# A change to a kernel

A Trainium2 kernel in raw Bass. Each change is traced through the code before it is run; then its result is given, and at the end why.

## The inputs

From the reference program:

~~~python
kernel_name = 'mk_xattn_seq_d4_seqx_r8_53e653'
~~~

The reference program's inputs, by name, type and shape:

~~~text
x: float32 [32, 64, 256]
ctx_2048: float32 [32, 64, 256]
mask_Bx1xSxS2_ff0: float32 [32, 1, 64, 64]
mask_BxS2_ik0: int32 [32, 64]
L0_xattn_Wn: float32 [64, 64]
L0_xattn_bn: float32 [64]
L0_xattn_Wm: float32 [64, 64]
L0_xattn_bm: float32 [64]
L0_xattn_Wl: float32 [64, 64]
L0_xattn_bl: float32 [64]
L0_xattn_Wo: float32 [64, 64]
L0_xattn_bo: float32 [64]
L1_xattn_ln1_scale: float32 [256]
L1_xattn_ln1_offset: float32 [256]
L1_xattn_wq1: float32 [256, 2048]
L1_xattn_bq1: float32 [2048]
L1_xattn_wk1: float32 [256, 2048]
L1_xattn_bk1: float32 [2048]
L1_xattn_wv1: float32 [256, 2048]
L1_xattn_bv1: float32 [2048]
L1_xattn_wo1: float32 [2048, 256]
L1_xattn_bo1: float32 [256]
L1_xattn_bias_k1: float32 [1, 1, 16, 128]
L1_xattn_bias_v1: float32 [1, 1, 16, 128]
L1_xattn_ln2_scale: float32 [256]
L1_xattn_ln2_offset: float32 [256]
L1_xattn_wq2: float32 [256, 2048]
L1_xattn_bq2: float32 [2048]
L1_xattn_wk2: float32 [256, 2048]
L1_xattn_bk2: float32 [2048]
L1_xattn_wv2: float32 [256, 2048]
L1_xattn_bv2: float32 [2048]
L1_xattn_wo2: float32 [2048, 256]
L1_xattn_bo2: float32 [256]
L1_xattn_bias_k2: float32 [1, 1, 16, 128]
L1_xattn_bias_v2: float32 [1, 1, 16, 128]
L1_xattn_ln_mlp_scale: float32 [256]
L1_xattn_ln_mlp_offset: float32 [256]
L1_xattn_w_fc1: float32 [256, 1024]
L1_xattn_b_fc1: float32 [1024]
L1_xattn_w_fc2: float32 [1024, 256]
L1_xattn_b_fc2: float32 [256]
L2_xattn_Wq: float32 [256, 256]
L2_xattn_bq: float32 [256]
L2_xattn_Wk: float32 [256, 64]
L2_xattn_bk: float32 [64]
L2_xattn_Wv: float32 [256, 64]
L2_xattn_bv: float32 [64]
L2_xattn_Wo: float32 [256, 256]
L2_xattn_bo: float32 [256]
L2_xattn_gamma: float32 [256]
L2_xattn_beta: float32 [256]
L3_xattn_q_w: float32 [256, 256]
L3_xattn_q_b: float32 [256]
L3_xattn_kv_w: float32 [256, 512]
L3_xattn_kv_b: float32 [512]
L3_xattn_out_w: float32 [256, 256]
L3_xattn_out_b: float32 [256]
L3_xattn_postnorm_w: float32 [256]
L3_xattn_mlp_w1: float32 [256, 1024]
L3_xattn_mlp_b1: float32 [1024]
L3_xattn_mlp_w2: float32 [1024, 256]
L3_xattn_mlp_b2: float32 [256]
~~~

## The kernel

This version passes the check below. Parts that the changes do not touch are left out, as marked.

~~~python
import concourse.bass as bass
from concourse import mybir
from contextlib import ExitStack
import numpy as np
F32 = mybir.dt.float32
F32R = mybir.dt.float32r
I32 = mybir.dt.int32
ALU = mybir.AluOpType
ACT = mybir.ActivationFunctionType
X_AXIS = mybir.AxisListType.X
B, T, D = 32, 64, 256
P = 128
PAIRS = B * T // P
KT = D // P
TOK = B * T
BLK = 512
NBLK = TOK // BLK
PPB = BLK // P
H1, K1 = 16, 128
HG = 4
NG = H1 // HG
FF = 1024
FT = FF // P
# ... lines 24 to 38 left out
    def sb(self, name, shape, dt=F32):
        return self.stack.enter_context(self.nc.sbuf_tensor(f"{self.tag}_{name}", shape, dt))
# ... lines 41 to 48 left out
    def ps(self, name, shape=(P, 512)):
        size, at = int(np.prod(shape[1:])), self.banks * BANK
        self.banks += -(-size // BANK)
        assert self.banks <= PSUM_BANKS, name
        view = self.psum[0:shape[0], at:at + size]
        dims = " ".join(f"d{n}" for n in range(len(shape) - 1))
        sizes = {f"d{n}": s for n, s in enumerate(shape[1:])}
        return view.rearrange(f"p ({dims}) -> p {dims}", **sizes) if len(shape) > 2 else view
    def sem(self, name):
        self.sems.append(self.stack.enter_context(self.nc.semaphore(f"{self.tag}_{name}")))
        return self.sems[-1]
# ... lines 60 to 74 left out
ROWS = 5 * H1 + 3 * KT + FT
# ... lines 76 to 208 left out
def phase_layer0(nc, A, G, loads):
    with Mem(nc, "l0", G.psum) as m:
        c_fix = [m.sb(f"c_fix{i}", [P, D]) for i in range(2)]
        mix = m.sb("mix", [P, 2, D])
        prob = [m.sb(f"prob{i}", [P, 2, 2, D]) for i in range(2)]
# ... lines 214 to 217 left out
        rsum = m.sb("rsum", [P, 4])
        mix_ps = m.ps("mix_ps", (P, 2, D))
        y_ps = m.ps("y_ps", (P, 2, P))
        s_ps = [m.ps(f"s_ps{i}", (P, 2, D)) for i in range(2)]
        t_ps = [m.ps(f"t_ps{i}", (P, 2, D)) for i in range(2)]
        o_ps = m.ps("o_ps", (P, D))
        c_fixed, mix_psum, mix_done, s_psum = (m.sem(n) for n in ("c_fixed", "mix_psum", "mix_done", "s_psum"))
        max_done, exp_done, rsum_done, prob_done = (m.sem(n) for n in ("max_done", "exp_done", "rsum_done", "prob_done"))
        t_psum, t_act, t_dve = (m.sem(n) for n in ("t_psum", "t_act", "t_dve"))
        y_psum, y_done, o_psum, x_done = (m.sem(n) for n in ("y_psum", "y_done", "o_psum", "x_done"))
# ... lines 228 to 373 left out
def phase_layer1(nc, A, G, w, mlp):
# ... lines 375 to 378 left out
    KP = T + 1
    BR = 2 * H1 + 1
    CHUNKS = HG * PPB
    GROUPS = ((0, 6), (6, 12), (12, 16))
    stage_qk, stage_vo, normed, raw = w.stage_qk, w.stage_vo, w.normed, w.raw
    q_scale = float(K1) ** -0.5
    with Mem(nc, "att", G.psum) as m:
        q_sb = G.q_sb
        v_sb = m.sb("v_sb", [P, PPB, HG * K1])
        pt = m.sb("pt", [P, HG, 2, 2, 2, T])
# ... lines 389 to 392 left out
        soft = m.sb("soft", [P, CHUNKS, KP])
        prob = m.sb("prob", [P, CHUNKS, T])
        rmax, rsum, rinv = (m.sb(n, [P, CHUNKS]) for n in ("rmax", "rsum", "rinv"))
# ... lines 396 to 401 left out
        s_ps = [s_bank[n][:, 0:(b - a) * KP].rearrange("p (c k) -> p c k", k=KP) for n, (a, b) in enumerate(GROUPS)]
        c_ps = m.ps("c_ps", (P, 2, HG, P))
        o_full = m.ps("o_ps")
        v_ps = [q_ps, k_ps]
        o_ps = [o_full[:, 0:D], c_ps[:, 1, 0:2, :].rearrange("p h n -> p (h n)")]
        bt_ps = o_full[0:BR, :]
        f_ps = s_bank[0:KT]
        t_ps = [s_bank[n][:, :].rearrange("p (h a n) -> p h a n", h=2, a=2) for n in range(2)]
# ... lines 410 to 414 left out
        q_psum, k_psum, v_psum, s_psum, c_psum, o_psum, bt_psum, t_psum = (m.sem(n) for n in
# ... lines 416 to 419 left out
        max_done, shifted, exp_done, sum_done, inv_done, prob_ready = (m.sem(n) for n in
# ... lines 421 to 442 left out
        with nc.Block() as block:
# ... lines 444 to 473 left out
            def _(pool):
# ... lines 475 to 509 left out
                def low_features(blk):
                    cols = slice(blk % NBLK * BLK, (blk % NBLK + 1) * BLK)
# ... lines 512 to 544 left out
            def _(pe):
# ... lines 546 to 581 left out
                def queries_keys(j, h):
                    g, b = divmod(j, NBLK)
                    cols = slice(b * BLK, (b + 1) * BLK)
# ... lines 585 to 599 left out
                def values(j, pp):
                    pe.wait_ge(wv_ready, j // NBLK + 1)
                    for p in (2 * pp, 2 * pp + 1):
# ... lines 603 to 606 left out
                        cols = slice((j % NBLK * PPB + p) * P, (j % NBLK * PPB + p + 1) * P)
# ... lines 608 to 613 left out
                def context(j, pp):
                    if pp == 0:
                        if j == NI - 1:
                            pe.wait_ge(pt_copied, 4)
                        else:
                            pe.wait_ge(pt_ready, j + 1)
                        for copied in v_ready:
                            pe.wait_ge(copied, 2 * j + 2)
                        if j:
                            pe.wait_ge(x_added, PPB * j)
                    for p in (2 * pp, 2 * pp + 1):
                        if pp:
                            pe.wait_ge(ot_ready, PPB * j + p - 1)
                        for h in range(HG):
                            mm = pe.matmul(c_ps[:, p % 2, h, :], v_sb[:, p, h * K1:(h + 1) * K1],
                                           pt[:, h, pp, p % 2, :, :].rearrange("p u t -> p (u t)"), start=True, stop=True)
                        mm.then_inc(c_psum, 1)
                def outputs(j):
                    last = last_group(j)
                    pe.wait_ge(ot_ready, PPB * (j + 1))
                    pe.wait_ge(wo_ready, j // NBLK + 1)
                    if last:
                        pe.wait_ge(bt_done, 2 * bias_index(j) + 2)
                        pe.wait_ge(bvo_in, 64 * NG * (layer_of(j) + 1))
                    for p in range(PPB):
                        if j or p >= 2:
                            pe.wait_ge(x_added, PPB * j + p - 1)
                        for h in range(HG):
                            for t, (a, b) in enumerate(split_products(ot_hi[:, p, h, :], ot_lo[:, p, h, :],
                                                                      wo_hi[:, h, :], wo_lo[:, h, :])):
                                mm = pe.matmul(o_ps[p % 2], a, b, start=(h == 0 and t == 0),
                                               stop=(not last and h == HG - 1 and t == 2))
                        if last:
                            mm = pe.matmul(o_ps[p % 2], bp_t[:, p // 2, p % 2, :, :].rearrange("p u t -> p (u t)"),
                                           G.bvo[:, layer_of(j), :], start=False, stop=True)
                        mm.then_inc(o_psum, 1)
# ... lines 650 to 697 left out
            def _(act):
# ... lines 699 to 723 left out
                def features(blk):
                    cols = slice(blk % NBLK * BLK, (blk % NBLK + 1) * BLK)
# ... lines 726 to 782 left out
            def _(dve):
# ... lines 784 to 793 left out
                def normalize(j, group):
                    a, b = GROUPS[group]
                    done = len(GROUPS) * j + group + 1
                    dve.wait_ge(exp_done, done)
                    dve.tensor_reduce(rsum[:, a:b], soft[:, a:b, :], X_AXIS, ALU.add).then_inc(sum_done, 1)
                    dve.wait_ge(sum_done, done)
                    dve.reciprocal(rinv[:, a:b], rsum[:, a:b]).then_inc(inv_done, 1)
                    dve.wait_ge(inv_done, done)
                    dve.tensor_tensor(prob[:, a:b, :], soft[:, a:b, 0:T],
                                      rinv[:, a:b].unsqueeze(2).to_broadcast([P, b - a, T]), ALU.mult).then_inc(prob_ready, 1)
# ... lines 804 to 849 left out
                def low_features(blk):
                    cols = slice(blk % NBLK * BLK, (blk % NBLK + 1) * BLK)
# ... lines 852 to 912 left out
def phase_mlp(nc, G, tag, feat_hi, feat_lo, w, b1, func, out):
    LAG, RING = 2, 4
    with Mem(nc, tag, G.psum) as m:
# ... lines 916 to 922 left out
        out_ps = [m.ps(f"out_ps{n}", (P, D)) for n in range(PPB)]
        b2_added, w2_high = m.sem("b2_added"), m.sem("w2_high")
        w2_ready, stored = [m.sem(f"w2_ready{n}") for n in range(2)], m.sem("stored")
        hid_psum, raw_done, hi_done, act_ready, out_psum, x_done = (m.sem(n) for n in
            ("hid_psum", "raw_done", "hi_done", "act_ready", "out_psum", "x_done"))
        with nc.Block() as block:
# ... lines 929 to 944 left out
            def _(pe):
                def up(j, f, first):
# ... lines 947 to 949 left out
                    for k in range(KT):
                        cols = slice(f * P, (f + 1) * P)
# ... lines 952 to 957 left out
                def down(j, f, first):
# ... lines 959 to 961 left out
                    for p in range(PPB):
                        if f == 0 and not first:
                            pe.wait_ge(x_done, PPB * (j - 1) + p + 1)
                        cols = slice(p * P, (p + 1) * P)
# ... lines 966 to 981 left out
            def _(act):
                for raw_w, hi_w, _ in halves:
                    act.activation(hi_w, raw_w, ACT.Copy).then_inc(w2_high, 1)
# ... lines 985 to 995 left out
            def _(dve):
                raw_w, hi_w, lo_w = halves[0]
                dve.wait_ge(w2_high, 1)
                dve.tensor_tensor(lo_w, raw_w, hi_w.bitcast(F32), ALU.subtract).then_inc(w2_ready[0], 1)
                def block_of_tokens(j, first):
                    for f in range(FT):
# ... lines 1002 to 1005 left out
                        dve.tensor_tensor(act_lo[f % RING][:, :], act_raw[f % 2][:, :], act_hi[f % RING][:, :].bitcast(F32),
                                          ALU.subtract).then_inc(act_ready, 1)
                    for p in range(PPB):
# ... lines 1009 to 1011 left out
                        dve.tensor_tensor(x, out_ps[p][:, :], x, ALU.add).then_inc(x_done, 1)
# ... lines 1013 to 1015 left out
def grouped_operands(m, A):
    w = Operands()
    w.wq, w.wkv, w.wo = m.sb("wq2", [P, KT, D]), m.sb("wkv2", [P, KT, 2, 64]), m.sb("wo2", [P, KT, D])
    w.rows, w.o_bias = m.sb("rows2", [4, P]), m.sb("o_bias2", [P, D])
    name = lambda n: A[f"L2_xattn_{n}"]
    q_bias = name("bq").rearrange("(v c g d) -> c g v d", v=8, c=2, g=2)
    w.loads = [(w.rows[c:c + 1, 64 * g:64 * g + 64].rearrange("o (v d) -> o v d", d=8), q_bias[c:c + 1, g]) for c in range(2) for g in range(2)] + \
# ... lines 1023 to 1026 left out
              [(w.wo[64 * g + 8 * v:64 * g + 8 * v + 8, :, :],
                name("Wo")[32 * v:32 * v + 32, :].rearrange("(c g d) n -> g d c n", c=2, g=2)[g]) for v in range(8) for g in range(2)] + \
              [(w.o_bias[:, :], name("bo").rearrange("(o n) -> o n", o=1).partition_broadcast(P))]
    return w
def phase_mlp_grouped_attention(nc, A, G, w, b1, g, loads, loads3):
    LAG, RING = 2, 4
    HD, TILES, ROWS = 8, 4, 32
    HALVES = 2
    LAST = NBLK - 1
    score_scale = float(HD) ** -0.5
    with Mem(nc, "mg", G.psum) as m:
        w1_hi, w1_lo = w.w1_hi, w.w1_lo
        w2_hi, w2_lo = (m.sb(n, [P, FT, D], F32R) for n in ("w2_hi", "w2_lo"))
        halves = [tuple(t[:, f:f + FT // 2, :] for t in (w.w2, w2_hi, w2_lo)) for f in (0, FT // 2)]
# ... lines 1041 to 1078 stand in the diff
            return slice(2 * half, 2 * half + 2)
        with nc.Block() as block:
            @block.sync
            def _(sp):
                for c in range(2):
                    sp.dma_start(mask[T * c:T * c + T, :, :],
# ... lines 1085 to 1087 left out
                load(nc, sp, loads3, late)
            @block.gpsimd
            def _(pool):
                def subtract(p, half):
# ... lines 1092 to 1111 stand in the diff
                        p = n // 2
                        pool.tensor_tensor(G.x_res[:, p, :], G.x_res[:, p, :], w.b2[:, :], ALU.add).then_inc(b2_added, 1)
                    elif n < 2 * KT * NBLK:
# ... lines 1115 to 1129 stand in the diff
                    for n, (a, b) in enumerate(products):
                        mm = pe.matmul(out, a, b, start=(n == 0), stop=(n == len(products) - 1))
                    return mm
                def up(j, f):
# ... lines 1134 to 1142 left out
                def down(j, f):
# ... lines 1144 to 1146 left out
                    for p in range(PPB):
                        bank, at = divmod(p, 2)
                        if f == 0 and j and at == 0:
                            pe.wait_ge(mlp_done, 2 * (j - 1) + bank + 1)
# ... lines 1151 to 1153 left out
                        for t, (a, b) in enumerate(split_products(act_hi[f % RING][:, cols_], act_lo[f % RING][:, cols_],
                                                                  w2_hi[:, f, :], w2_lo[:, f, :])):
                            mm = pe.matmul(out_ps[bank][:, D * at:D * at + D], a, b, start=False,
# ... lines 1157 to 1159 left out
                def turn_features(blk):
                    pe.wait_ge(mlp_done, 2 * blk + 2)
                    if blk:
                        pe.wait_ge(f_moved, KT * blk)
                    for k, bank in enumerate((p_bank, c_bank) if blk < LAST else out_ps):
                        for i in range(PPB):
                            mm = pe.transpose(bank[:, i * P:(i + 1) * P], G.x_res[:, PPB * blk + i, k * P:(k + 1) * P], G.ident[:, :])
                        mm.then_inc(f_psum, 1)
                def project(p):
                    x_new, ctx = (t[:, :, p * P:(p + 1) * P] for t in (feat_f, G.ctx_f))
                    if p == 0:
                        pe.wait_ge(f_moved, KT * LAST)
# ... lines 1172 to 1177 stand in the diff
                    accumulate(v_ps, [(ctx[:, k, :], g.wkv[:, k, 1, :]) for k in range(KT)]).then_inc(p_psum, 1)
                def scores(p):
                    pe.wait_ge(q_done, p + 1)
                    pe.wait_ge(k_done, p + 1)
                    if p:
                        pe.wait_ge(masked, 2 * p)
                    else:
                        pe.wait_ge(raw_done, NBLK * FT)
                    for b in range(2):
                        for i in range(TILES):
                            rows = slice(ROWS * i, ROWS * (i + 1))
                            mm = pe.matmul(s_ps[:, i, :, b, :], q_sb[rows, p % 2, b, :, :].rearrange("p c t -> p (c t)"),
# ... lines 1190 to 1223 stand in the diff
                        up(j, f)
                        if f >= LAG:
                            down(j, f - LAG)
                        if (j, f) == (1, 2):
                            pe.wait_ge(arrived, 16 * len(loads))
                            pe.transpose(cols_ps, g.rows[:, :], G.ident[0:4, 0:4]).then_inc(cols_psum, 1)
                        if (j, f) == (1, 4):
                            pe.wait_ge(bv_done, 1)
                            accumulate(bias_ps, [(bv_wide[:, :], g.wo[:, c, :]) for c in range(2)]).then_inc(bias_psum, 1)
                        if (j, f) == (2, 1):
                            pe.wait_ge(cols_done, 1)
                            pe.wait_ge(bias_done, 1)
# ... lines 1236 to 1242 left out
                            project(0)
                        if (j, f) == (LAST, 6):
                            project(1)
                    if j == LAST:
# ... lines 1247 to 1253 stand in the diff
                    if there(t):
# ... lines 1255 to 1268 stand in the diff
                    if blk == 0:
                        act.wait_ge(joined, KT * NBLK)
                    for k, bank in enumerate((p_bank, c_bank) if blk < LAST else out_ps):
                        act.wait_ge(f_psum, KT * blk + k + 1)
                        act.activation(feat_f[:, k, blk * BLK:(blk + 1) * BLK], bank[:, :], ACT.Copy).then_inc(f_moved, 1)
                def exponent(p, half):
                    act.wait_ge(shifted, 2 * p + half + 1)
                    s = soft[p % 2][half].rearrange("p i v b t -> p (i v b t)")
# ... lines 1277 to 1284 stand in the diff
                        act.wait_ge(s_psum, p - 1)
                    if p >= 4:
                        act.wait_ge(c_psum, p - 3)
                    for c in range(2):
                        a = act.activation(q_sb[:, p % 2, :, c, :], q_ps[:, c, :].rearrange("p (b t) -> p b t", b=2),
# ... lines 1290 to 1305 stand in the diff
                    for f in range(FT):
                        n = FT * j + f
                        act.wait_ge(hid_psum, n + 1)
                        if n >= 2:
# ... lines 1310 to 1312 left out
                            move_features(0)
                        if (j, f) == (2, 4):
                            move_features(1)
                        if (j, f) == (LAST, 2):
# ... lines 1317 to 1323 stand in the diff
                for t in range(1, PAIRS + 3):
                    if there(t - 2):
                        exponent(t - 2, 1)
                    if t >= 2 and there(t):
# ... lines 1328 to 1337 stand in the diff
                        move_turned(t - 2, 1)
            @block.vector
            def _(dve):
                def add_mask(p, half):
# ... lines 1342 to 1348 stand in the diff
                                             mask[:, 2 * p:2 * p + 2, :].rearrange("p b t -> p (b t)").unsqueeze(1)
                                             .to_broadcast([P, 8, P]), ALU.mult, ALU.add).then_inc(masked, 1)
                    dve.wait_ge(masked, 2 * p + half + 1)
# ... lines 1352 to 1365 stand in the diff
                    if p >= 2:
                        dve.wait_ge(s_psum, p - 1)
                    dve.scalar_tensor_tensor(k_bd[:, p % 2, :, :], k_ps.unsqueeze(1).to_broadcast([P, 4, P]), cols[:, 2:3],
# ... lines 1369 to 1374 stand in the diff
                        first = PPB * j + 2 * bank
                        dve.wait_ge(b2_added, first + 2)
                        dve.wait_ge(out_psum, 2 * j + bank + 1)
                        x = G.x_res[:, first:first + 2, :].rearrange("p b d -> p (b d)")
                        dve.tensor_tensor(x, out_ps[bank], x, ALU.add).then_inc(mlp_done, 1)
                def order_weights(k):
                    dve.tensor_copy(wk[:, k, :].rearrange("p (g c) -> p g c", g=2), g.wkv[:, k, 0, :].unsqueeze(1).to_broadcast([P, 2, 64]))
                    return dve.tensor_copy(wq[:, k, :].rearrange("p (g v d) -> p g v d", g=4, v=8),
                                           g.wq[:, k, :].rearrange("p (v g d) -> p g v d", v=8, g=4))
                dve.tensor_tensor(zero[:, :], w.w2[:, 0:2, :].rearrange("p f d -> p (f d)"), w.w2[:, 0:2, :].rearrange("p f d -> p (f d)"),
                                  ALU.subtract).then_inc(zero_made, 1)
                raw_w, hi_w, lo_w = halves[0]
                dve.wait_ge(w2_high, 1)
                dve.tensor_tensor(lo_w, raw_w, hi_w.bitcast(F32), ALU.subtract).then_inc(w2_ready[0], 1)
                for j in range(NBLK):
                    for f in range(FT):
# ... lines 1391 to 1394 left out
                        dve.tensor_tensor(act_lo[f % RING], act_raw[f % 2], act_hi[f % RING].bitcast(F32),
                                          ALU.subtract).then_inc(act_ready, 1)
# ... lines 1397 to 1401 left out
                        if (j, f) == (1, 2):
                            dve.tensor_reduce(folded[:, :], G.ident[:, :].rearrange("p (i r) -> p r i", i=TILES), X_AXIS, ALU.add).then_inc(folded_made, 1)
                            dve.wait_ge(folded_made, 1)
                            dve.tensor_reduce(spread[:, :], folded[:, :].rearrange("p (v d) -> p v d", v=4), X_AXIS, ALU.add).then_inc(spread_made, 1)
                        if (j, f) == (1, 3):
                            dve.wait_ge(cols_psum, 1)
                            dve.tensor_copy(cols[:, :], cols_ps).then_inc(cols_done, 1)
                            dve.wait_ge(cols_done, 1)
                            dve.tensor_copy(bv_wide[:, :], cols[:, 3:4].to_broadcast([P, P])).then_inc(bv_done, 1)
                        if (j, f) == (1, 5):
                            dve.wait_ge(bias_psum, 1)
                            dve.tensor_tensor(g.o_bias[:, :], g.o_bias[:, :], bias_ps, ALU.add).then_inc(bias_done, 1)
                        if (j, f) == (LAST, 4):
                            dve.wait_ge(spread_made, 1)
                            place_keys(0)
                        if (j, f) == (LAST, 6):
                            place_keys(1)
                    if j < LAST:
# ... lines 1420 to 1437 stand in the diff
    name = lambda n: A[f"L3_xattn_{n}"]
    w = Operands()
    w.wkv, w.wq, w.wo, w.affine, w.o_bias, _, _, _, w.mask = G.late
    w.rows, w.mask_t = m.sb("rows3", [12, P]), m.sb("mask_t3", [T, 2 * B], I32)[:, 0:B]
# ... lines 1442 to 1457 left out
def phase_latent_attention(nc, A, G, w, feat_hi, feat_lo, splits):
    NH, HD = 16, 16
    TILES, ROWS = 4, 32
    SPLIT_AT = (4, 9)
    with Mem(nc, "l3", G.psum) as m:
        wk, wv = m.sb("wk", [P, KT, D]), m.sb("wv", [P, KT, D])
        cols, bv_wide = m.sb("cols", [P, 12]), m.sb("bv_wide", [P, KT, P])
        masked, keep = w.mask[:, :].bitcast(F32), m.sb("keep", [P, B])
# ... lines 1466 to 1470 left out
        rmax, lift = m.sb("rmax", [P, TILES, ROWS]), m.sb("lift", [P, 4, P], F32R)
        pt = m.sb("pt", [P, TILES, 2, 2, 2, T])
# ... lines 1473 to 1477 left out
        rinv, ctx_n, ot = m.sb("rinv", [P, NH]), m.sb("ctx_n", [P, NH, HD]), m.sb("ot", [P, 2, P])
        s_ps = m.ps("s_ps", (P, TILES, 2, 2, P))
        k_ps, v_ps, c_bank, q_bank = m.ps("k_ps", (P, 2, 2, P)), m.ps("v_ps", (P, 2, D)), m.ps("c_bank"), m.ps("q_bank")
        c_ps = c_bank[:, 0:NH * (HD + 1)].rearrange("p (h d) -> p h d", h=NH)
        ct_ps = c_bank[:, 0:D].rearrange("p (c n) -> p c n", c=2)
# ... lines 1483 to 1485 left out
        o_ps = k_ps[:, 0, :, :].rearrange("p s n -> p (s n)")
# ... lines 1487 to 1490 left out
        f_psum, f_moved, w_high = m.sem("f_psum"), m.sem("f_moved"), m.sem("w_high")
        spread_made, own_made, diag_made, pick_made, rmax_zero = (m.sem(n) for n in
            ("spread_made", "own_made", "diag_made", "pick_made", "rmax_zero"))
        w_ready, cols_psum, cols_done, bv_done, bias_psum, bias_done, masked_done, keep_done = (m.sem(n) for n in
            ("w_ready", "cols_psum", "cols_done", "bv_done", "bias_psum", "bias_done", "masked_done", "keep_done"))
        gap_step, chosen, ones_done, bias_added = (m.sem(n) for n in ("gap_step", "chosen", "ones_done", "bias_added"))
        q_psum, k_psum, v_psum, q_done, k_done, v_done = (m.sem(n) for n in
            ("q_psum", "k_psum", "v_psum", "q_done", "k_done", "v_done"))
        a_psum, max_done, mt_psum, lift_done, b_psum, exp_done = (m.sem(n) for n in
            ("a_psum", "max_done", "mt_psum", "lift_done", "b_psum", "exp_done"))
        c_psum, inv_done, norm_done, ct_psum, ot_done, o_psum, x_done = (m.sem(n) for n in
            ("c_psum", "inv_done", "norm_done", "ct_psum", "ot_done", "o_psum", "x_done"))
        def there(pair):
            return 0 <= pair < PAIRS
        def batch(b):
            return slice(T * b, T * b + T)
        with nc.Block() as block:
# ... lines 1508 to 1579 left out
            def _(pe):
                def accumulate(out, products):
                    for n, (a, b) in enumerate(products):
                        mm = pe.matmul(out, a, b, start=(n == 0), stop=(n == len(products) - 1))
                    return mm
# ... lines 1585 to 1643 left out
                def context(p):
                    pe.wait_ge(exp_done, 2 * p + 2)
                    pe.wait_ge(v_done, 2 * p + 2)
                    pe.wait_ge(ones_done, p + 1)
                    if p:
                        pe.wait_ge(ot_done, p)
                    for h in range(NH):
                        c, i, h2 = h // 8, h % 8 // 2, h % 2
                        for b in range(2):
                            mm = pe.matmul(c_ps[batch(b), h, :], pt[:, i, b, c, h2, :], v_one[:, p % 2, b, h, :], start=True, stop=True)
                    mm.then_inc(c_psum, 1)
                def turn_context(p):
                    pe.wait_ge(norm_done, p + 1)
                    for c in range(2):
                        mm = pe.transpose(ct_ps[:, c, :], ctx_n[:, 8 * c:8 * c + 8, :].rearrange("p h d -> p (h d)"), G.ident[:, :])
                    mm.then_inc(ct_psum, 1)
                def outputs(p):
                    pe.wait_ge(ot_done, p + 1)
                    pe.wait_ge(k_done, 2 * min(p + 4, PAIRS))
                    accumulate(o_ps, [(ot[:, c, :], w.wo[:, c, :]) for c in range(KT)]).then_inc(o_psum, 1)
# ... lines 1664 to 1760 left out
            def _(dve):
# ... lines 1762 to 1772 left out
                def normalize(p):
                    dve.wait_ge(c_psum, p + 1)
                    dve.reciprocal(rinv[:, :], c_ps[:, :, HD]).then_inc(inv_done, 1)
                    dve.wait_ge(inv_done, p + 1)
                    if p:
                        dve.wait_ge(ct_psum, p)
                    dve.tensor_tensor(ctx_n[:, :, :], c_ps[:, :, 0:HD], rinv[:, :].unsqueeze(2).to_broadcast([P, NH, HD]),
                                      ALU.mult).then_inc(norm_done, 1)
# ... lines 1781 to 1821 left out
                def move_context(p):
# ... lines 1823 to 1825 left out
                    dve.tensor_copy(ot[:, :, :], ct_ps).then_inc(ot_done, 1)
                statistics(0)
                dve.memset(rmax[:, :, :], 0.0).then_inc(rmax_zero, 1)
                dve.wait_ge(cols_psum, 1)
                dve.tensor_copy(cols[:, :], cols_ps).then_inc(cols_done, 1)
                dve.wait_ge(cols_done, 1)
                dve.tensor_copy(bv_wide[:, :, :], cols[:, 4:6].unsqueeze(2).to_broadcast([P, KT, P])).then_inc(bv_done, 1)
                standardize(0)
                statistics(1)
                dve.tensor_scalar(keep[0:T, :], w.mask_t, 0, None, ALU.not_equal).then_inc(keep_done, 1)
                dve.memset(keep[T:P, :], 1.0).then_inc(keep_done, 1)
                dve.tensor_reduce(diag[:, :], G.ident[:, :].rearrange("p (i r) -> p r i", i=TILES)[:, 0:4, :], X_AXIS, ALU.add).then_inc(diag_made, 1)
                standardize(1)
                dve.wait_ge(bias_psum, 1)
                dve.tensor_tensor(w.o_bias[:, :], w.o_bias[:, :], bias_ps, ALU.add).then_inc(bias_done, 1)
                dve.tensor_scalar(masked, w.mask[:, :], 0, None, ALU.is_equal).then_inc(masked_done, 1)
                dve.wait_ge(diag_made, 1)
                dve.tensor_reduce(own[:, 0:1], diag[:, :], X_AXIS, ALU.add).then_inc(own_made, 1)
                dve.wait_ge(own_made, 1)
                dve.tensor_copy(pick[:, :], own[:, 0:1].to_broadcast([P, P])).then_inc(pick_made, 1)
                dve.wait_ge(pick_made, 1)
                dve.wait_ge(spread_made, 3)
                dve.tensor_reduce(own[:, :], spread[:, :].rearrange("p (h e) -> p e h", e=2), X_AXIS, ALU.add).then_inc(own_made, 1)
# ... lines 1849 to 1873 left out
def build(nc, A, out):
    G = Global()
    with Mem(nc, "g") as m:
        G.psum = m.stack.enter_context(nc.psum_tensor("psum", [P, PSUM_BANKS * BANK], F32))
        G.x_res = m.sb("x_res", [P, PAIRS, D])
        G.ident = m.sb("ident", [P, P])
        G.minus_half = m.sb("minus_half", [P, 2 * PAIRS])
        G.stats = m.sb("stats", [P, PAIRS, 6])
        G.ctx_f = m.sb("ctx_f", [P, KT, TOK])
        G.cols = m.sb("cols", [P, 2, ROWS])
        wide = ([P, KT * FF], F32R)
        (G.wv_hi, G.wv_lo, G.wo_hi, G.wo_lo, G.wide_hi, G.wide_lo, G.q_sb), G.mlp_act, G.late = m.pile("weights",
            [("wv_hi", [P, KT, HG * K1], F32R), ("wv_lo", [P, KT, HG * K1], F32R), ("wo_hi", [P, HG, D], F32R), ("wo_lo", [P, HG, D], F32R),
             ("wide_hi", *wide), ("wide_lo", *wide), ("q_sb", [P, HG, BLK], F32)],
            [("act_raw0", [P, BLK], F32), ("act_raw1", [P, BLK], F32)] + [(f"act_hi{n}", [P, BLK], F32R) for n in range(4)] +
            [(f"act_lo{n}", [P, BLK], F32R) for n in range(2)],
            [("wkv3", [P, KT, 2 * D], F32), ("wq3", [P, KT, D], F32), ("wo3", [P, KT, D], F32), ("affine3", [P, 2, D], F32),
             ("o_bias3", [P, D], F32), ("b2_3", [P, D], F32), ("w1_3", [P, KT, FF], F32), ("w2_3", [P, FT, D], F32), ("mask3", [P, TOK], I32)])
        layer2, layer3 = grouped_operands(m, A), latent_operands(m, G, A)
# ... lines 1893 to 1899 stand in the diff
            with Mem(nc, "c") as mc:
                G.ctx_tok = mc.sb("ctx_tok", [P, PAIRS, D])
                G.w_t = mc.sb("w_t", [P, 4, P])
                G.bias0 = mc.sb("bias0", [P, 4])
                G.obias = mc.sb("obias", [P, 1])
                G.xn = mc.sb("xn", [P, 2 * PAIRS, D])
                phase_setup(nc, A, G)
                phase_layer0(nc, A, G, layer1.first_loads)
            (G.feat_hi, G.feat_lo), (G.soft,) = ms.pile("feat_halves",
                [("feat_hi", [P, KT, TOK], F32R), ("feat_lo", [P, KT, TOK], F32R)], [("soft", [P, 4, TOK], F32)])
            mlp1 = layer1_mlp_operands(ms, G, A)
            phase_layer1(nc, A, G, layer1, mlp1)
            phase_mlp_grouped_attention(nc, A, G, mlp1, G.cols[:, 0, 5 * H1 + 3 * KT:ROWS], layer2, layer2.loads,
                                        layer3.loads + mlp3.loads)
        with Mem(nc, "narrow") as mn:
            G.feat_f = mn.sb("feat_f", [P, KT, TOK])
# ... lines 1916 to 1934 left out
~~~

## The check

Each version is built for the chip and then run in the instruction-level simulator with its race detector on. The run must end, and the outputs must be finite and agree with the reference within bounds. A version can fail by a data race, a semaphore race, a deadlock, NaN or inf, wrong values, a read of memory that it has not written, or a refusal by the build. The simulator fills memory that was never written with NaN and refuses most reads of bytes that still belong to an earlier tile. The race detector takes semaphore waits and drains, with what follows from them, as order. Queue order serves between TensorE's matmuls and transposes, except in the row-tile case below; on another engine it does not order a compute instruction's write after an earlier compute instruction's read, whatever the distance. It also counts as data races, when nothing orders them, two engines on one PSUM bank and 32-partition quadrant, reads included; two matmuls from different row tiles of one tiling mode into one bank and quadrant; and two Pool instructions in which different Q7 cores both read or both write the same 16 partitions, the cores being counted from each operand's start partition. A wait on an engine's compute instruction covers its earlier compute instructions. Most reads of SBUF or PSUM bytes last written under another tensor's name are refused, padding included.

## Change 1, to the kernel above

~~~diff
--- before.py
+++ after.py
@@ -1041,38 +1041,38 @@
         act_raw, act_hi = w.act_raw, w.act_hi
         act_lo = w.act_lo + [m.sb(f"act_lo{n}", [P, BLK], F32R)[:, :] for n in range(RING - len(w.act_lo))]
         wq, wk = m.sb("wq", [P, KT, D]), m.sb("wk", [P, KT, P])
-        cols, bv_wide, one = m.sb("cols", [P, 4]), m.sb("bv_wide", [P, P]), m.sb("one", [1, P])
+        cols, bv_wide = m.sb("cols", [P, 4]), m.sb("bv_wide", [P, P])
         mask = m.sb("mask", [P, B, T])
         folded, spread = m.sb("folded", [P, ROWS]), m.sb("spread", [P, 4])
         q_sb, k_bd = m.sb("q_sb", [P, 2, 2, 2, T]), m.sb("k_bd", [P, 2, 4, P])
-        v_bd = m.sb("v_bd", [P, 4, 2, 2, 2 * ROWS])
-        prob = m.sb("prob", [P, TILES, 2, 4, T])
+        v_bd = m.sb("v_bd", [P, 4, 8, 2, HD + 1])
+        ctx_n = m.sb("ctx_n", [P, 2, 16, HD])
         zero = m.sb("zero", [P, BLK], F32R)
-        rmax, rsum, rinv = (m.sb(n, [P, HALVES, 16]) for n in ("rmax", "rsum", "rinv"))
+        rmax, rinv = m.sb("rmax", [P, HALVES, 16]), m.sb("rinv", [P, 2, 16])
         ot = m.sb("ot", [P, 2, P])
         feat_f, pt = G.feat_f, G.pt
         soft = [[G.soft[:, 2 * parity + half, 0:2 * BLK].rearrange("p (i v b t) -> p i v b t", i=2, v=4, b=2) for half in range(HALVES)]
                 for parity in range(2)]
-        s_ps, t_ps = m.ps("s_ps", (P, TILES, 4, 2, T)), m.ps("t_ps", (P, 2, 2, 2, P))
+        s_ps, t_ps = m.ps("s_ps", (P, TILES, 4, 2, T)), m.ps("t_ps", (P, 2, 4, P))
         p_bank, c_bank = m.ps("p_bank"), m.ps("c_bank")
         hid_ps = [s_ps[:, n, :, :, :].rearrange("p v b t -> p (v b t)") for n in range(RING)]
-        out_ps = [t_ps[:, n, :, :, :].rearrange("p b q n -> p (b q n)") for n in range(2)]
+        out_ps = [t_ps[:, n, :, :].rearrange("p v n -> p (v n)") for n in range(2)]
         q_ps, k_ps, v_ps = p_bank[:, 0:D].rearrange("p (c n) -> p c n", c=2), p_bank[:, D:D + P], p_bank[:, D + P:D + P + 64]
-        c_ps, o_ps = c_bank[:, 0:D].rearrange("p (b c t) -> p b c t", b=2, c=2), c_bank[:, 0:D]
+        c_ps = c_bank[:, 0:2 * 16 * (HD + 1)].rearrange("p (b h d) -> p b h d", b=2, h=16)
+        ct_ps, o_ps = c_bank[:, 0:D].rearrange("p (b c t) -> p b c t", b=2, c=2), p_bank[:, 0:D]
         cols_ps, bias_ps = p_bank[:, 0:4], c_bank[:, 0:D]
         arrived, mask_in, late = m.sem("arrived"), m.sem("mask_in"), m.sem("late")
         b2_added, w2_high, joined, w2_ready = m.sem("b2_added"), m.sem("w2_high"), m.sem("joined"), [m.sem(f"w2_ready{n}") for n in range(2)]
         hid_psum, raw_done, hi_done, act_ready, out_psum, mlp_done = (m.sem(n) for n in
             ("hid_psum", "raw_done", "hi_done", "act_ready", "out_psum", "mlp_done"))
         f_psum, f_moved = m.sem("f_psum"), m.sem("f_moved")
-        zero_made, v_zero, folded_made, spread_made, one_made = (m.sem(n) for n in ("zero_made", "v_zero", "folded_made", "spread_made", "one_made"))
+        zero_made, v_zero, v_ones, folded_made, spread_made = (m.sem(n) for n in ("zero_made", "v_zero", "v_ones", "folded_made", "spread_made"))
         w_ready, cols_psum, cols_done, bv_done, bias_psum, bias_done = (m.sem(n) for n in
             ("w_ready", "cols_psum", "cols_done", "bv_done", "bias_psum", "bias_done"))
         p_psum, q_done, v_done, k_done = (m.sem(n) for n in ("p_psum", "q_done", "v_done", "k_done"))
-        s_psum, masked, max_done, shifted, exp_done, sum_done, inv_done, prob_ready = (m.sem(n) for n in
-            ("s_psum", "masked", "max_done", "shifted", "exp_done", "sum_done", "inv_done", "prob_ready"))
-        t_psum, pt_done, c_psum, ot_done, o_psum, x_done = (m.sem(n) for n in
-            ("t_psum", "pt_done", "c_psum", "ot_done", "o_psum", "x_done"))
+        s_psum, masked, max_done, shifted, exp_done = (m.sem(n) for n in ("s_psum", "masked", "max_done", "shifted", "exp_done"))
+        t_psum, pt_done, c_psum, inv_done, norm_done, ct_psum, ot_done, bias_added, o_psum, x_done = (m.sem(n) for n in
+            ("t_psum", "pt_done", "c_psum", "inv_done", "norm_done", "ct_psum", "ot_done", "bias_added", "o_psum", "x_done"))
         def there(pair):
             return 0 <= pair < PAIRS
         def tiles(half):
@@ -1092,20 +1092,15 @@
                     pool.wait_ge(max_done, 2 * p + half + 1)
                     s = soft[p % 2][half].rearrange("p i v b t -> p (i v b) t")
                     pool.tensor_tensor(s, s, rmax[:, half, :].unsqueeze(2).to_broadcast([P, 16, T]), ALU.subtract).then_inc(shifted, 1)
-                def normalize(p, half):
-                    pool.wait_ge(inv_done, 2 * p + half + 1)
-                    if p:
-                        pool.wait_ge(t_psum, 2 * p + half - 1)
-                    for n in range(2):
-                        i = 2 * half + n
-                        pool.tensor_tensor(prob[:, i, :, :, :].rearrange("p b v t -> p v b t"), soft[p % 2][half][:, n, :, :, :],
-                                           rinv[:, half, 8 * n:8 * n + 8].rearrange("p (v b) -> p v b", v=4).unsqueeze(3)
-                                           .to_broadcast([P, 4, 2, T]), ALU.mult).then_inc(prob_ready, 1)
+                def add_bias(p):
+                    pool.tensor_tensor(G.x_res[:, p, :], G.x_res[:, p, :], g.o_bias[:, :], ALU.add).then_inc(bias_added, 1)
                 raw_w, hi_w, lo_w = halves[1]
                 pool.wait_ge(w2_high, 2)
                 pool.tensor_tensor(lo_w, raw_w, hi_w.bitcast(F32), ALU.subtract).then_inc(w2_ready[1], 1)
-                pool.memset(v_bd[:, :, :, :, :], 0.0).then_inc(v_zero, 1)
-                pool.memset(one[:, :], 1.0).then_inc(one_made, 1)
+                pool.memset(v_bd[:, :, :, :, :].rearrange("p r h b d -> p (r h b d)"), 0.0).then_inc(v_zero, 1)
+                pool.wait_ge(v_zero, 1)
+                for b in range(2):
+                    pool.memset(v_bd[T * b:T * b + T, :, :, b, HD:HD + 1].rearrange("p r h o -> p (r h) o"), 1.0).then_inc(v_ones, 1)
                 for n in range(NBLK * FT):
                     pool.wait_ge(hid_psum, n + 1)
                     if n % 2 == 0:
@@ -1115,15 +1110,13 @@
                         k, q = divmod(n // 2, NBLK)
                         whole, hi, lo = (t[:, k, q * BLK:(q + 1) * BLK] for t in (G.ctx_f, G.ctx_hi, G.ctx_lo))
                         pool.tensor_tensor(whole, hi.bitcast(F32), lo.bitcast(F32), ALU.add).then_inc(joined, 1)
-                for t in range(PAIRS + 2):
-                    if there(t - 2):
-                        normalize(t - 2, 0)
-                    if there(t - 1):
-                        subtract(t - 1, 0)
-                    if there(t - 2):
-                        normalize(t - 2, 1)
-                    if there(t - 1):
-                        subtract(t - 1, 1)
+                pool.wait_ge(bias_done, 1)
+                pool.wait_ge(f_psum, KT * NBLK)
+                pool.wait_ge(mlp_done, 2 * NBLK)
+                for p in range(PAIRS):
+                    subtract(p, 0)
+                    add_bias(p)
+                    subtract(p, 1)
             @block.tensor
             def _(pe):
                 def accumulate(out, products):
@@ -1172,6 +1165,8 @@
                         pe.wait_ge(joined, KT * NBLK)
                     if p:
                         pe.wait_ge(k_done, p)
+                    if p >= 4:
+                        pe.wait_ge(x_done, p - 3)
                     for c in range(2):
                         accumulate(q_ps[:, c, :], [(wq[:, k, c * P:(c + 1) * P], x_new[:, k, :]) for k in range(KT)])
                     accumulate(k_ps, [(wk[:, k, :], ctx[:, k, :]) for k in range(KT)])
@@ -1190,34 +1185,34 @@
                                            k_bd[rows, p % 2, :, b * T:(b + 1) * T], start=True, stop=True)
                     mm.then_inc(s_psum, 1)
                 def turn(p, half):
-                    pe.wait_ge(prob_ready, 4 * p + 2 * half + 2)
+                    pe.wait_ge(exp_done, 2 * p + half + 1)
                     if p or half:
                         pe.wait_ge(pt_done, 2 * p + half)
                     else:
                         pe.wait_ge(f_moved, KT * NBLK)
                     for n in range(2):
-                        for b in range(2):
-                            for q in range(2):
-                                mm = pe.transpose(t_ps[:, n, b, q, :],
-                                                  prob[:, 2 * half + n, b, 2 * q:2 * q + 2, :].rearrange("p v t -> p (v t)"), G.ident[:, :])
+                        for v in range(4):
+                            mm = pe.transpose(t_ps[:, n, v, :], soft[p % 2][half][:, n, v, :, :].rearrange("p b t -> p (b t)"), G.ident[:, :])
                     mm.then_inc(t_psum, 1)
                 def context(p):
                     pe.wait_ge(pt_done, 2 * p + 2)
                     pe.wait_ge(v_done, p + 1)
                     if p:
-                        pe.wait_ge(x_done, p)
+                        pe.wait_ge(ot_done, p)
+                    for i in range(TILES):
+                        for v in range(4):
+                            mm = pe.matmul(c_ps[:, :, 4 * i + v, :], pt[:, p % 2, i, v, :], v_bd[:, p % 4, 4 * (i % 2) + v, :, :],
+                                           start=True, stop=True)
+                    mm.then_inc(c_psum, 1)
+                def turn_context(p):
+                    pe.wait_ge(norm_done, p + 1)
                     for b in range(2):
-                        for q in range(2):
-                            for i in range(TILES):
-                                mm = pe.matmul(c_ps[ROWS * i:ROWS * (i + 1), b, :, :].rearrange("p c t -> p (c t)"),
-                                               v_bd[:, p % 4, b, i % 2, ROWS * q:ROWS * (q + 1)], pt[:, p % 2, i, b, q, :],
-                                               start=(q == 0), stop=(q == 1))
-                    mm.then_inc(c_psum, 1)
+                        mm = pe.transpose(ct_ps[:, b, :, :].rearrange("p c t -> p (c t)"), ctx_n[:, b, :, :].rearrange("p h d -> p (h d)"), G.ident[:, :])
+                    mm.then_inc(ct_psum, 1)
                 def outputs(p):
                     pe.wait_ge(ot_done, p + 1)
-                    for c in range(2):
-                        pe.matmul(o_ps, ot[:, c, :], g.wo[:, c, :], start=(c == 0), stop=False)
-                    pe.matmul(o_ps, one[:, :], g.o_bias[0:1, :], start=False, stop=True).then_inc(o_psum, 1)
+                    pe.wait_ge(k_done, min(p + 4, PAIRS))
+                    accumulate(o_ps, [(ot[:, c, :], g.wo[:, c, :]) for c in range(KT)]).then_inc(o_psum, 1)
                 pe.wait_ge(zero_made, 1)
                 for j in range(NBLK):
                     for f in range(FT):
@@ -1247,7 +1242,6 @@
                         scores(0)
                     for f in range(FT - LAG, FT):
                         down(j, f)
-                pe.wait_ge(one_made, 1)
                 for t in range(2, PAIRS + 3):
                     if there(t - 1):
                         scores(t - 1)
@@ -1255,14 +1249,15 @@
                         project(t)
                     if t == 2:
                         turn_features(LAST)
-                    if there(t - 3):
-                        context(t - 3)
                     if there(t - 2):
                         turn(t - 2, 0)
                     if there(t - 3):
-                        outputs(t - 3)
+                        turn_context(t - 3)
                     if there(t - 2):
                         turn(t - 2, 1)
+                        context(t - 2)
+                    if there(t - 3):
+                        outputs(t - 3)
             @block.scalar
             def _(act):
                 def move_features(blk):
@@ -1277,8 +1272,10 @@
                     act.activation(s, s, ACT.Exp).then_inc(exp_done, 1)
                 def move_turned(p, half):
                     act.wait_ge(t_psum, 2 * p + half + 1)
-                    act.activation(pt[:, p % 2, tiles(half), :, :, :].rearrange("p i b q n -> p (i b q n)"),
-                                   t_ps[:, :, :, :, :].rearrange("p i b q n -> p (i b q n)"), ACT.Copy).then_inc(pt_done, 1)
+                    if p >= 2:
+                        act.wait_ge(c_psum, p - 1)
+                    act.activation(pt[:, p % 2, tiles(half), :, :].rearrange("p i v n -> p (i v n)"),
+                                   t_ps[:, :, :, :].rearrange("p i v n -> p (i v n)"), ACT.Copy).then_inc(pt_done, 1)
                 def move_projected(p):
                     act.wait_ge(p_psum, p + 1)
                     if p >= 2:
@@ -1290,16 +1287,14 @@
                                            ACT.Identity, bias=cols[:, c:c + 1])
                     a.then_inc(q_done, 1)
                     for b in range(2):
-                        for u in range(2):
-                            a = act.activation(
-                                v_bd[T * u:T * u + T, p % 4, b, :, :].rearrange("p h (q x) -> p h q x", x=16)[:, :, 0:4:3, 8 * u:8 * u + 8],
-                                v_ps[T * b:T * b + T, :].rearrange("p (h q u d) -> p h q u d", h=2, q=2, u=2)[:, :, :, u, :], ACT.Copy)
+                        a = act.activation(v_bd[T * b:T * b + T, p % 4, :, b, 0:HD],
+                                           v_ps[T * b:T * b + T, :].rearrange("p (h d) -> p h d", h=8), ACT.Copy)
                     a.then_inc(v_done, 1)
                 def move_context(p):
-                    act.wait_ge(c_psum, p + 1)
+                    act.wait_ge(ct_psum, p + 1)
                     if p:
                         act.wait_ge(o_psum, p)
-                    act.activation(ot[:, :, :].rearrange("p c (b t) -> p b c t", b=2), c_ps, ACT.Copy).then_inc(ot_done, 1)
+                    act.activation(ot[:, :, :].rearrange("p c (b t) -> p b c t", b=2), ct_ps, ACT.Copy).then_inc(ot_done, 1)
                 for raw_w, hi_w, _ in halves:
                     act.activation(hi_w, raw_w, ACT.Copy).then_inc(w2_high, 1)
                 for j in range(NBLK):
@@ -1317,7 +1312,7 @@
                             move_features(2)
                         if (j, f) == (LAST, 4):
                             act.wait_ge(cols_done, 1)
-                            act.wait_ge(v_zero, 1)
+                            act.wait_ge(v_ones, 2)
                             move_projected(0)
                         if (j, f) == (LAST, 6):
                             move_projected(1)
@@ -1328,10 +1323,10 @@
                         move_projected(t)
                     if t == 2:
                         move_features(LAST)
+                    if there(t - 2):
+                        move_turned(t - 2, 0)
                     if there(t - 3):
                         move_context(t - 3)
-                    if there(t - 2):
-                        move_turned(t - 2, 0)
                     if there(t - 1):
                         exponent(t - 1, 0)
                     if there(t - 2):
@@ -1342,7 +1337,7 @@
                     if half == 0:
                         dve.wait_ge(s_psum, p + 1)
                     if p >= 2:
-                        dve.wait_ge(prob_ready, 4 * (p - 2) + 2 * half + 2)
+                        dve.wait_ge(t_psum, 2 * (p - 2) + half + 1)
                     s = soft[p % 2][half]
                     dve.scalar_tensor_tensor(s.rearrange("p i v b t -> p (i v) (b t)"),
                                              s_ps[:, tiles(half), :, :, :].rearrange("p i v b t -> p (i v) (b t)"), score_scale,
@@ -1352,14 +1347,14 @@
                     if p:
                         dve.wait_ge(shifted, 2 * p + half - 1)
                     dve.tensor_reduce(rmax[:, half, :], s.rearrange("p i v b t -> p (i v b) t"), X_AXIS, ALU.max).then_inc(max_done, 1)
-                def invert(p, half):
-                    dve.wait_ge(exp_done, 2 * p + half + 1)
-                    dve.tensor_reduce(rsum[:, half, :], soft[p % 2][half].rearrange("p i v b t -> p (i v b) t"),
-                                      X_AXIS, ALU.add).then_inc(sum_done, 1)
-                    dve.wait_ge(sum_done, 2 * p + half + 1)
+                def normalize(p):
+                    dve.wait_ge(c_psum, p + 1)
                     if p:
-                        dve.wait_ge(prob_ready, 4 * (p - 1) + 2 * half + 2)
-                    dve.reciprocal(rinv[:, half, :], rsum[:, half, :]).then_inc(inv_done, 1)
+                        dve.wait_ge(ct_psum, p)
+                    dve.reciprocal(rinv[:, :, :], c_ps[:, :, :, HD]).then_inc(inv_done, 1)
+                    dve.wait_ge(inv_done, p + 1)
+                    dve.tensor_tensor(ctx_n[:, :, :, :], c_ps[:, :, :, 0:HD], rinv[:, :, :].unsqueeze(3).to_broadcast([P, 2, 16, HD]),
+                                      ALU.mult).then_inc(norm_done, 1)
                 def place_keys(p):
                     dve.wait_ge(q_done, p + 1)
                     dve.wait_ge(v_done, p + 1)
@@ -1369,6 +1364,7 @@
                                              spread[:, :].unsqueeze(2).to_broadcast([P, 4, P]), ALU.add, ALU.mult).then_inc(k_done, 1)
                 def add_output(p):
                     dve.wait_ge(o_psum, p + 1)
+                    dve.wait_ge(bias_added, p + 1)
                     dve.tensor_tensor(G.x_res[:, p, :], o_ps, G.x_res[:, p, :], ALU.add).then_inc(x_done, 1)
                 def add_block(j):
                     for bank in range(2):
@@ -1420,18 +1416,15 @@
                         add_block(j)
                 dve.wait_ge(mask_in, 32)
                 for t in range(1, PAIRS + 3):
+                    if there(t - 3):
+                        normalize(t - 3)
                     if there(t - 1):
                         add_mask(t - 1, 0)
-                    if there(t - 2):
-                        invert(t - 2, 1)
-                    if there(t - 1):
                         add_mask(t - 1, 1)
                     if t == 1:
                         add_block(LAST)
                     if t >= 2 and there(t):
                         place_keys(t)
-                    if there(t - 1):
-                        invert(t - 1, 0)
                     if there(t - 3):
                         add_output(t - 3)
 def latent_operands(m, G, A):
@@ -1893,7 +1886,7 @@
         mlp3 = mlp_operands(G, *(A[f"L3_xattn_{n}"] for n in ("mlp_w1", "mlp_w2", "mlp_b2")))
         with Mem(nc, "split") as ms:
             (G.ctx_hi, G.ctx_lo), (G.feat_f, G.pt) = ms.pile("ctx_halves",
-                [("ctx_hi", [P, KT, TOK], F32R), ("ctx_lo", [P, KT, TOK], F32R)], [("feat_f", [P, KT, TOK], F32), ("pt", [P, 2, 4, 2, 2, P], F32)])
+                [("ctx_hi", [P, KT, TOK], F32R), ("ctx_lo", [P, KT, TOK], F32R)], [("feat_f", [P, KT, TOK], F32), ("pt", [P, 2, 4, 4, P], F32)])
             G.lhs = ms.sb("lhs", [P, 2, H1, 2])
             G.bvo = ms.sb("bvo", [P, 2, D])
             layer1 = layer1_operands(G, A)
~~~

### Trace

1. Hunks in order.
- Allocations: `one`, `prob`, `rsum` go. `v_bd` becomes [P,4,8,2,9]; `ctx_n` [P,2,16,8] is new; `rinv` [P,2,16]. `t_ps` becomes (P,2,4,P), two banks as before. `c_ps` is `c_bank[:, 0:288]`, `ct_ps` is `c_bank[:, 0:256]`, `o_ps` moves to `p_bank[:, 0:D]`. New semaphores: `v_ones`, `norm_done`, `ct_psum`, `bias_added`.
- Pool: `normalize` removed, `add_bias` added, ones memset into column HD of `v_bd`, new main loop.
- PE: `project` waits on `x_done`; `turn` transposes `soft`; new `context` and `turn_context`; `outputs` loses the bias matmul; new loop order.
- ACT: `move_turned`, the `v_bd` copy, `move_context` from `ct_ps`, the `v_ones` wait, new order.
- DVE: `add_mask` waits on `t_psum`; `normalize` replaces `invert`; `add_output` waits on `bias_added`; new order.
- `G.pt` becomes [P,2,4,4,P], 4096 elements as before.

2. Is `p_bank` shared safely now that it holds `o_ps`? PE order in trip t: scores(t-1), project(t), turn(t-2,0), turn_context(t-3), turn(t-2,1), context(t-2), outputs(t-3).
- outputs(p) waits `k_done >= min(p+4,16)`, which means place_keys(p+3) is done. That instruction waited `q_done` and `v_done` >= p+4, so the ACT reads of `q_ps` and `v_ps` for project(p+3) are done too. For p=12 the count is 16; p=13..15 stay at 16.
- project(p) for p>=4 waits `x_done >= p-3`, i.e. add_output(p-4), the reader of outputs(p-4) from trip p-1. project(3) comes before outputs(0).
- DVE add_output(p) against ACT move_projected(p+4): the latter waits `p_psum`, behind project(p+4), behind `x_done >= p+1`.
- outputs(13) to (15) have no project in front. outputs(p) waits `ot_done >= p+1`, which follows `ct_psum`, `norm_done >= p+1` and normalize(p) in DVE trip p+3. add_output(p-1) stands in DVE trip p+2, so the wait on normalize(p) covers it. The tail is ordered by that chain.

3. `c_bank` cycle. context(p) writes `c_ps`; normalize(p) waits `c_psum >= p+1`; turn_context(p) waits `norm_done >= p+1`; move_context(p) waits `ct_psum >= p+1`; context(p+1) waits `ot_done >= p+1`. One engine holds the bank at a time. Earlier users are `bias_ps` and turn_features for blk < LAST. PE waits `bias_done` at (2,1), and turn(0,0) waits `f_moved >= KT*NBLK` before context(0). `ot` is rewritten only after `o_psum >= p`. `ctx_n` is rewritten after `ct_psum >= p`.

4. Is `rinv` overwritten under the previous multiply? reciprocal(p) writes `rinv`, which tensor_tensor(p-1) read on the same engine, where queue order does not count. `dve.wait_ge(ct_psum, p)` precedes the reciprocal; turn_context(p-1) waited `norm_done >= p`, so that wait supplies the order. The read after the write has `inv_done >= p+1`.

5. `soft` reuse. add_mask(p,half) overwrites the slot that turn(p-2,half) read. That turn raises `t_psum` to 2(p-2)+half+1, exactly the new wait: p=2, half 0 waits 1; p=15, half 1 waits 28. turn waited `exp_done`, which followed `shifted`, so the ACT and Pool accesses are covered as well. `rmax` keeps its `shifted >= 2p+half-1` wait, and Pool still subtracts in the order (p,0), (p,1).

6. `t_ps` and `pt`. turn(p,half) waits `pt_done >= 2p+half`, the previous copy. move_turned(p) waits `c_psum >= p-1`, context(p-2), the last reader of slot p%2. context(p) waits `pt_done >= 2p+2`.

7. `v_bd`. The zero memset covers all of it. `pool.wait_ge(v_zero, 1)` precedes both ones memsets, which write partitions 0-63 and 64-127 in different columns. The question is the Pool rule: cores counted from each operand's start partition give cores 0-3 for both, but the partitions differ, so no 16 partitions are shared. The zero memset wrote 64-127 with cores 4-7, and the `v_zero` wait orders it. ACT waits `v_ones >= 2`. The merge `(r h)` has steps 144 and 18, with 8*18=144. Slot p%4 is rewritten after `c_psum >= p-3`, context(p-4).

8. Pool `add_bias` on `G.x_res[:, p, :]`. Earlier readers are the turn_features transposes, covered by `f_psum >= 8`. Earlier writers are add_block, covered by `mlp_done >= 8`, and Pool's own b2 add, which add_block waited for through `b2_added`. `g.o_bias` is covered by `bias_done`, and the load filled all partitions by `partition_broadcast(P)`. add_output waits `bias_added >= p+1`. All operands of the looped Pool instructions start at partition 0, so cores match. No PSUM operand goes to Pool.

9. Deadlock at the start? Pool now holds subtract(0,0) until `f_psum >= 8`. PE trip 2 runs scores(1), which needs `masked >= 2`. DVE trip 1 runs add_mask(0,0) and (0,1); p=0 skips the `shifted` wait. add_block(LAST) follows and gives `mlp_done` 8. project(2) needs `k_done >= 2`, given in the MLP loop. turn_features(LAST) then gives `f_psum` 8. ACT trip 1 stops at exponent(0,0) until Pool moves, and PE needs nothing from ACT before that: `f_moved >= 6` came at (LAST,2). ACT trip 2 runs exponent(0,1), move_projected(2), move_features(LAST), releasing turn(0,0).

10. Steady trip, t=5. DVE normalize(2) needs context(2) from PE trip 4. add_mask(4,·) needs scores(4) and `t_psum` 5 and 6 from trip 4. scores(4) needs `masked >= 8` and `k_done >= 5`, both from DVE trip 4. project(5) needs add_output(1), end of DVE trip 4. ACT exponent(3,1), move_projected(5), move_turned(3,0), move_context(2), exponent(4,0), move_turned(3,1) pair with PE's order. exponent(4,0) needs only DVE add_mask(4,0) and Pool. outputs(2) needs place_keys(5), which sits before add_output(2). No cycle forms. The last trip, t=18, has only normalize, turn_context, move_context, outputs and add_output for p=15.

11. Values. The transpose of `soft[:, n, v]` gives partitions (b,t) of keys and columns (c,t) of queries. The block-diagonal `v_bd` separates b in the output [128,2,9]. Column HD sums the exponentials; after the maximum is subtracted one term is exp(0), so the reciprocal is finite.
- Head: partition of `q_ps[:, c]` is (g,v,d) with g=2c+gg, by `order_weights`. Tile i has gg=i//2 and v8=4(i%2)+v. `v_bd` head `4*(i%2)+v` matches.
- `ctx_n` row index is (4i+v)*8+d = 64gg+8*v8+d, the partition of `w.wo[64*g+8*v ...]`, with c as column block. `ct_ps` (b,c,t) to `ot` (c,b,t) is the old copy.
- The old context used value columns 32(i%2)+16q+8u, head 4(i%2)+2q+u, the same mapping. The bias is added once.

12. Legality. Each context matmul writes 2x9 strided columns inside one bank, with start and stop set, on disjoint columns. The Trainium skill, "PSUM — Partial Sum Buffer", states that `first_mm` clears bits and not data, so earlier heads survive. It calls a non-contiguous output slow, not illegal. All new matmuls use 128 rows, and scores writes other banks. normalize has one PSUM input. SBUF shrinks since `prob` is gone, and the bank count stays 8. The unused semaphores add none beyond the old count.

13. No fault was found. The riskiest new access is outputs(13..15) overwriting `o_ps` in `p_bank` with no direct `x_done` wait; `pe.wait_ge(ot_done, p + 1)` closes it through `norm_done`. The remaining risk is the builder's view of the strided matmul output. The version is expected to pass.

Verdict before the run: it passes the check (chance of passing: 80 in 100).

### Result

The version failed with a data race.

~~~text
RaceCondition: Serialization hazard (Pool instruction with Q7 core 0 writing SBUF partitions 64-79 then Pool instruction with Q7 core 4 writing SBUF partitions 64-79): the earlier instruction is Pool instruction #184 and engine Pool is only synchronized with Pool instructions through #182 when the current instruction issues; two Q7 cores both reading, or both writing, the same 16 SBUF partitions at the same time can corrupt data and hang the Pool engine (seen on trn2 hardware). Make the Pool engine wait for the earlier instruction's completion before it issues the current one.
Earlier instruction:
I-12453 :  PL Memset out=[dt.float32@mg_v_bd_set+36881:[[576, 64], [18, 32]]] mode=Const constant=1065353216  update:S[mg_v_ones]++1
Current instruction:
I-12455 :  PL TensorTensor wait:S[mg_hid_psum]>=1 out=[dt.float32@g_x_res_set:[[4096, 128], [1, 256]]] in=[dt.float32@g_x_res_set:[[4096, 128], [1, 256]], dt.float32@split_b2_set:[[256, 128], [1, 256]]] op=AluOpType.add  update:S[mg_b2_added]++1
~~~

## Trying a fix

The message names Pool instruction #184, a ones memset with 64 partitions and offset 36881 = 64*576 + 17. That is b=1, column HD of its second half, in `v_bd`. Cores are counted from the start partition, 64, so core 0 writes partitions 64-79. The current instruction, the b2 add into `G.x_res[:, p, :]`, starts at partition 0, so its core 4 writes the same partitions. Pool is synchronized only through #182, the zero memset, by `pool.wait_ge(v_zero, 1)`; `hid_psum` does not cover #184. The change added these half-height memsets. Step 7 compares their cores only with each other and the zero memset, never with the Pool instructions that follow. Pool must have a wait or an explicit drain, before the first b2 add, from which the completion of the b=1 memset, #184, follows. One wait on `v_ones` there covers every later Pool instruction; both halves must stay, since their columns differ. No other printed Pool operand in this phase starts off partition 0.

~~~diff
--- before.py
+++ after.py
@@ -1102,4 +1102,5 @@
                 for b in range(2):
                     pool.memset(v_bd[T * b:T * b + T, :, :, b, HD:HD + 1].rearrange("p r h o -> p (r h) o"), 1.0).then_inc(v_ones, 1)
+                pool.wait_ge(v_ones, 2)
                 for n in range(NBLK * FT):
                     pool.wait_ge(hid_psum, n + 1)
~~~

The two memsets raise `v_ones` to exactly 2, so the new wait is satisfiable and puts #184 before the b2 add. Nothing in front of it depends on later Pool work, so no deadlock arises, and no memory or semaphore is added. The bank, `soft` and `v_bd` hand-overs recounted from the printed lines hold. The remaining risk is a second fault in the new main loop or in the strided context output, which the early stop may have hidden. Chance of passing: 86 in 100.

The patched version passed the check.

The pass confirms that completion of the b=1 ones memset, #184, was the missing order (the b=0 memset starts at partition 0, so its cores match those of the add, and only the count of 2 shows that #184 is done), and that no second fault lay behind it in the simulator; the patched version was not run on a chip. The wait cures the fault and gives up only the overlap of the memsets' tail with the first b2 add.

## Why change 1 failed

The rule comes from the check and the message: two different Q7 cores may not both read, or both write, the same 16 partitions unordered, even in different tensors. The Trainium skill, "GPSIMD Engine Reference", adds that consecutive Pool instructions are no barrier between cores. Before the change both memsets in front of the loop started at partition 0, so the cores matched those of the adds. The message reports corruption and hangs on trn2.

The trace in hindsight. Step 7 applied the right rule but stopped one instruction short. It found that the cores "give cores 0-3 for both, but the partitions differ", and tested the b=1 memset against its sibling and the zero memset before it, not against the Pool instruction after it.

Step 8 then said "All operands of the looped Pool instructions start at partition 0, so cores match". That compares the looped instructions only with each other. The failing version's only wait on `v_ones` stood on ACT at `(LAST, 4)`, which does not hold back the first b2 add on Pool.

Step 12 miscounted semaphores: `one_made`, `sum_done` and `prob_ready` go and four are added, one more in total. The passing run shows that this extra one still fits. Step 13 concluded "No fault was found" and looked for the remaining risk in `o_ps` and in the strided matmul output; the patched version passed with both unchanged.

To carry over. When a change adds a Pool instruction whose operand starts at another partition than those of other Pool instructions, compare its core-to-partition mapping with the Pool instructions both before and after it, whatever tensor they touch. Where different cores both read or both write the same 16 partitions, look for a wait or an explicit drain on Pool, between the two instructions, from which the earlier one's completion follows, directly or through other engines.
